# A change to a kernel

A Trainium2 kernel in raw Bass. Each change is traced through the code before it is run; then its result is given, and at the end why.

## The inputs

From the reference program:

~~~python
kernel_name = 'mk_adaln_attn_ffn_d1_seqx_r4_2ea6de'
~~~

The reference program's inputs, by name, type and shape:

~~~text
x: float32 [8, 256, 1024]
itok_B_0_23: int32 [8]
itok_B_3_7: int32 [8]
L0_cond_W: float32 [1024, 1024]
L0_cond_b: float32 [1024]
L0_cond_lora_As: float32 [32, 1024, 16]
L0_cond_lora_Bs: float32 [32, 16, 1024]
L0_attn_w_q: float32 [1024, 1024]
L0_attn_w_k: float32 [1024, 256]
L0_attn_w_v: float32 [1024, 256]
L0_attn_w_o: float32 [1024, 1024]
L0_cond2_weight: float32 [8, 1024, 1024]
L0_ffn_router_w: float32 [4, 1024]
L0_ffn_A: float32 [4, 16, 1024]
L0_ffn_B: float32 [4, 1024, 16]
~~~

## The kernel

This version passes the check below. Parts that the changes do not touch are left out, as marked.

~~~python
from contextlib import ExitStack
import numpy as np
import concourse.bass as bass
from concourse import mybir
P = 128
B, T, D = 8, 256, 1024
KT = D // P
H, G, HD = 32, 8, 32
HG = H // G
NKV = G * HD
NQKV = D + 2 * NKV
R = 16
LORA_SCALE = 2.0
E = 4
ER = E * R
EC = ER + E
FFN_SCALE = 4.0
T2 = 2 * T
PAIRS = B // 2
# ... lines 20 to 25 left out
AX = mybir.AxisListType
BLOCKS = ["k0", "q0", "q1", "q2", "q3", "k1", "q4", "q5", "q6", "q7", "v0", "v1"]
NB = len(BLOCKS)
CHUNKS = 3
CB = NB // CHUNKS
VB = BLOCKS.index("v0")
# ... lines 32 to 36 left out
def f(ap):
    return ap.bitcast(F32)
BASE = 16512
SMALL = BASE
WQ = SMALL + 1024
VW = WQ + VB * 2 * D * 4
E0 = WQ + NB * 2 * D * 4
R0 = E0 + KT * 4 * R * 4
R1 = R0 + 32768
R2 = R1 + 19968
# ... lines 47 to 49 left out
    def at(name, shape, dt, offset):
        return nc.alloc_sbuf_tensor_at(name, shape, dt, offset=offset)
    return at
def fold_stage(nc, sem, at, ctx, wq, v_hi, v_lo, id_sb, idx_sb, ones, W, Wqkv, bias, lora_BT, ident, idx, idx2_sb, idx2,
# ... lines 54 to 66 left out
    psF = ctx.enter_context(nc.psum_tensor("psF", [P, 8, 512], F32))
# ... lines 68 to 282 left out
SEQ_READ = [u for u in SEQ if u[0] != "r"]
NR = len(SEQ_READ)
SEQ_QK = [u for u in SEQ if u[0] in "qk"]
STEPS = 2 * G
N = PAIRS * STEPS
LAST = N - STEPS
# ... lines 289 to 293 left out
        u, _, ks = w.lstrip("+").partition(":")
        first, end = (int(v) for v in ks.split("-")) if ks else (0, KT)
# ... lines 296 to 307 left out
def attend_stage(nc, sem, at, ctx, wq, v_hi, v_lo, id_sb, idx_sb, ones, nmax, nmax_parts, before, ahead, xT, lora_A, b_scratch,
# ... lines 309 to 327 left out
    psP = ctx.enter_context(nc.psum_tensor("psP", [P, 2, 512], F32))
    psS = ctx.enter_context(nc.psum_tensor("psS", [P, 2, 512], F32))
    psT = ctx.enter_context(nc.psum_tensor("psT", [P, 2, 512], F32))
    psO = ctx.enter_context(nc.psum_tensor("psO", [P, 2, T], F32))
    psM = ctx.enter_context(nc.psum_tensor("psM", [P, 512], F32))
    x_landed = [sem(f"x_landed{k}") for k in range(KT)]
    x_hi_done, x_lo_done, x_used = sem("x_hi_done"), sem("x_lo_done"), sem("x_used")
    a_landed, a_hi_done, a_lo_done = sem("a_landed"), sem("a_hi_done"), sem("a_lo_done")
    filled, b_landed = sem("filled"), sem("b_landed")
    proj_done, proj_act, proj_dve = sem("proj_done"), sem("proj_act"), sem("proj_dve")
# ... lines 338 to 349 left out
    st.proj_done, st.proj_act, st.proj_dve, st.s_max = proj_done, proj_act, proj_dve, s_max
    st.exp_done, st.pv_done, st.o_copied, st.o_stored = exp_done, pv_done, o_copied, o_stored
    st.rden_stored, st.x_used = rden_stored, x_used
# ... lines 353 to 368 left out
    def invert(dve, p):
        dve.wait_ge(den_landed, 16 * (p + 1))
        if p:
            dve.wait_ge(rden_stored, 16 * p)
        dve.reciprocal(rden_sb[:], den_sb[:]).then_inc(rden_done, 1)
    def store_rden(sp, p):
        sp.wait_ge(rden_done, p + 1)
        sp.dma_start(pair_rows(rden_scratch, p), rden_sb[:]).then_inc(rden_stored, 16)
    def load_x(sp, p, k):
        if p:
            sp.wait_ge(x_used, KT * (p - 1) + k + 1)
        elif k < KT - 1:
            sp.wait_ge(before.w_used, k + 1)
        else:
            sp.wait_ge(before.tile_done, CHUNKS * KT)
        sp.dma_start(both(x_raw[:, k, 1]), xT[2 * p:2 * p + 2, :, k].rearrange("b p t -> p b t")).then_inc(x_landed[k], 16)
# ... lines 385 to 543 left out
        def step(n):
            p, s = n // STEPS, n % STEPS
            more = n < N and p + 1 < PAIRS
            for unit_ in soon(n, 0):
                if unit_[1][0] == "v" or unit_[1] == "q0":
                    evacuate(*unit_)
            if 1 <= n <= N:
                act.wait_ge(turned, n)
                nc.scalar.activation(nmax_rows[:, (n - 1) % 2], psM[0:16, 0:P], ACT.Copy).then_inc(rows_done, 1)
            if 2 <= n <= N + 1:
                exp(n - 2, 0)
                exp(n - 2, 1)
            if n >= 3:
                copy_o(n - 3)
            for unit_ in soon(n, 0):
                if unit_[1][0] != "v" and unit_[1] != "q0":
                    evacuate(*unit_)
            for unit_ in soon(n, 1):
                evacuate(*unit_)
            if more:
                for k in X_HI.get((s, 0), ()):
                    split_x_hi(act, p + 1, k)
            if 2 <= n <= N + 1:
                exp(n - 2, 2)
                exp(n - 2, 3)
            if more and s == 8:
                split_a_hi(act, p + 1)
            for unit_ in late(n):
                evacuate(*unit_)
            if more:
                for k in X_HI.get((s, 1), ()):
                    split_x_hi(act, p + 1, k)
            ahead.scalar(act, n)
# ... lines 577 to 625 left out
        def step(n):
            p, s = n // STEPS, n % STEPS
            more = n < N and p + 1 < PAIRS
            if n < N:
                maxima(n, 0)
                maxima(n, 1)
            if more:
                for k in X_LO.get((s, 0), ()):
                    split_x_lo(dve, p + 1, k)
            for unit_ in late(n - 1) if n else [(0, "q1")]:
                evacuate(*unit_)
            for unit_ in soon(n, 0):
                if unit_[1] != "q0":
                    evacuate(*unit_)
            ahead.vector(dve, n, 0)
            if n < N:
                maxima(n, 2)
                maxima(n, 3)
                split_maxima(n)
            if p and n < N and s == 6:
                invert(dve, p - 1)
            if more and s == 8:
                split_a_lo(dve, p + 1)
            if more:
                for k in X_LO.get((s, 1), ()):
                    split_x_lo(dve, p + 1, k)
            for unit_ in soon(n, 0):
                if unit_[1] == "q0":
                    evacuate(*unit_)
            for unit_ in soon(n, 1):
                evacuate(*unit_)
            ahead.vector(dve, n, 1)
# ... lines 658 to 662 left out
    def tensor(pe):
# ... lines 664 to 674 left out
        def turn_rows(p):
            free(p, "t")
            pe.wait_ge(proj_dve, read_unit(p, "v3") + 1)
            for t in range(TILES):
                mm = pe.transpose(psP[0:32, bank(p, "t"), t * P:(t + 1) * P],
# ... lines 680 to 685 left out
        def project(p, u, first, end):
# ... lines 687 to 690 left out
            for k in range(first, end):
                for n_, (w, part) in enumerate(((0, 0), (0, 1), (1, 0))):
                    mm = pe.matmul(out, wq[:, i, w, k * P:(k + 1) * P], x[:, k, part],
# ... lines 694 to 700 left out
        def project_v(p, t, first, end):
# ... lines 702 to 709 left out
            for k in range(first, end):
# ... lines 711 to 716 left out
                mm = pe.matmul(out[:, c * V0:c * V0 + NKV], x[:, k, 0, toks], v_lo[:, k], start=False, stop=(k == KT - 1),
# ... lines 718 to 720 left out
        def low_rank_v(p, c):
            free(p, f"r{c}")
            for t in range(2):
                toks = slice(c * T + t * P, c * T + (t + 1) * P)
                mm = pe.matmul(psP[:, bank(p, f"r{c}"), t * NKV:(t + 1) * NKV], u_stack[:, toks],
# ... lines 726 to 740 left out
        def scores(n, i):
            p, g, c, slot = where(n)
            hp, qt = i // 2, i % 2
            if i == 0:
# ... lines 745 to 747 left out
                pe.wait_ge(q_dup[slot], 16 * ((G * p + g) // QS + 1))
# ... lines 749 to 752 left out
            for j in range(2):
                mm = pe.matmul(psS[:, i % 2, j * T:(j + 1) * T], q_stack[0:96, slot, c, 2 * hp + j, qt * P:(qt + 1) * P],
                               k_stack[0:96, c, g], start=True, stop=True)
            mm.then_inc(s_done, 1)
# ... lines 757 to 766 left out
        def outputs(n):
# ... lines 768 to 778 left out
            for h in range(HG):
                mm = pe.matmul(psO[HD * h:HD * h + HD, 1], ones[:], p_sum[:, h * T:(h + 1) * T], start=True, stop=True)
            mm.then_inc(pv_done, 1)
        def turn(n):
# ... lines 783 to 785 left out
            pe.transpose(psM[0:16, 0:P], f(nmax_parts[:, n % 2]), id_sb[:]).then_inc(turned, 1)
        def step(n):
            if n < N:
                scores(n, 0)
                scores(n, 1)
            run_work(n, 0)
            if n >= 3:
                outputs(n - 3)
            if 1 <= n <= N:
                turn(n - 1)
            if 2 <= n <= N + 1:
                scores_t(n - 2, 0)
                scores_t(n - 2, 1)
            if n < N:
                scores(n, 2)
                scores(n, 3)
            run_work(n, 1)
            if 2 <= n <= N + 1:
                scores_t(n - 2, 2)
                scores_t(n - 2, 3)
        for u in ("v0", "v1", "v2", "v3", "t", "k0", "q0", "q1"):
            start_unit(0, u, 0, KT)
        for n in range(N + 3):
            step(n)
    st.ahead_sync, st.ahead_scalar, st.ahead_vector = ahead_sync, ahead_scalar, ahead_vector
    st.sync, st.gpsimd, st.scalar, st.vector, st.tensor = sync, gpsimd, scalar, vector, tensor
    st.load_den, st.invert, st.store_rden = load_den, invert, store_rden
# ... lines 813 to 821 stand in the diff
    ROWS_LOAD = {13: range(4), 16: range(4, 6)}
    WO_LOAD = {1: [0], 2: [1], 3: [2], 4: [3], 5: [4], 6: [5], 7: [6], 8: [7]}
    WO_FREE = ["q1", "q1", "q1", "q2", "q3", "k1", "q4", "q5"]
    WO_SPLIT = {3 + k: k for k in range(KT)}
# ... lines 826 to 850 stand in the diff
    psX = ctx.enter_context(nc.psum_tensor("psX", [P, 2, 512], F32))
# ... lines 852 to 858 stand in the diff
    cond_hi_done, cond_lo_done, cond_used = sem("cond_hi_done"), sem("cond_lo_done"), sem("cond_used")
    ra_hi_done, ra_lo_done = sem("ra_hi_done"), sem("ra_lo_done")
    fb_hi_done, fb_lo_done = sem("fb_hi_done"), sem("fb_lo_done")
    g_copied = sem("g_copied")
    gt_done, gt_copied = sem("gt_done"), sem("gt_copied")
    mid_done = sem("mid_done")
    chain = sem("chain")
    shifted, gate_exp = sem("shifted"), sem("gate_exp")
# ... lines 867 to 889 stand in the diff
            if s == -2:
                sp.wait_ge(before.proj_done, unit(PAIRS - 1, "v3") + 1)
                for i in range(2):
                    sp.wait_ge(before.o_stored[i], 32 * G)
                load_o(sp, 0)
            return
        for k in WO_LOAD.get(s, ()):
# ... lines 897 to 932 stand in the diff
            if KT * n + k >= RAW:
                pool.wait_ge(cond_used, KT * n + k - RAW + 1)
            pool.dma_start(cond_raw[k % RAW][:], cond2[bass.ds(slot, 1), k].rearrange("s p d -> (s p) d")
                           ).then_inc(cond_landed[k % RAW], 16)
# ... lines 937 to 978 stand in the diff
            act.wait_ge(cond_used, r - SPLIT + 1)
        nc.scalar.activation(cond_hi[:, r % SPLIT], cond_raw[r % RAW][:], ACT.Copy).then_inc(cond_hi_done, 1)
    def cond_row_lo(dve, r):
# ... lines 982 to 989 stand in the diff
                pe.wait_ge(ra_lo_done, 1)
                pe.wait_ge(before.s_max, 4 * N)
            else:
                pe.wait_ge(g_copied, n)
        for i, (a, w) in enumerate(((ra_hi, cond_hi[:, r % SPLIT]), (ra_hi, cond_lo[r % RAW]),
                                    (ra_lo, cond_hi[:, r % SPLIT]))):
            for half in range(2):
                mm = pe.matmul(psG[0:EC, half], a[:, k], w[:, half * 512:(half + 1) * 512],
                               start=(k == 0 and i == 0), stop=(k == KT - 1 and i == 2))
        mm.then_inc(cond_used, 1)
    def ahead_scalar(act, n):
        s = n - LAST
        if s in WO_SPLIT:
            k = WO_SPLIT[s]
            act.wait_ge(wo_landed[k], 16)
            nc.scalar.activation(wq[:, k, 0], wo_raw[:, k, 1], ACT.Copy).then_inc(wo_hi_done, 1)
        if s == 2:
            scale_hi(act, 0)
        if s == 13:
            act.wait_ge(const_landed, 16)
            nc.scalar.activation(ra_hi[:], ra_raw[:], ACT.Copy).then_inc(ra_hi_done, 1)
        for r in ROWS_HI.get(s, ()):
            cond_row_hi(act, r)
        if s == 15:
            scale_hi(act, 1)
    def ahead_vector(dve, n, part):
        s = n - LAST
        if part == 1 and s in (1, 2):
            normalise(dve, 0, slice(KT // 2 * (s - 1), KT // 2 * s), s == 2)
        if part == 1 and s in (3, 4):
# ... lines 1020 to 1026 stand in the diff
        if part == 1 and s == 14:
            normalise(dve, 1)
        for r in ROWS_LO.get((s, part), ()):
            cond_row_lo(dve, r)
        if part == 0 and s == 16:
            scale_lo(dve, 1)
    def ahead_gpsimd(pool, n):
        s = n - LAST
        if s in WO_SPLIT:
            k = WO_SPLIT[s]
            pool.wait_ge(wo_hi_done, k + 1)
            pool.tensor_tensor(wq[:, k, 1], wo_raw[:, k, 1], f(wq[:, k, 0]), ALU.subtract).then_inc(wo_lo_done, 1)
        if s == 13:
            pool.wait_ge(before.proj_done, PAIRS * NS)
        if s in ROWS_LOAD:
            load_cond(pool, 0, ROWS_LOAD[s])
# ... lines 1043 to 1251 stand in the diff
    return st
_INS = ["xT", "itok_A", "itok_C", "W", "bias", "lora_A", "lora_BT", "Wqkv", "Wo", "cond2", "RA", "ffn_B", "ident"]
def build(nc, a, outT):
    oT = nc.dram_tensor("o_scratch", (B, P, G, T), F32).ap()
    den_scratch = nc.dram_tensor("den_scratch", (B, HG, G, T), F32).ap()
    rden_scratch = nc.dram_tensor("rden_scratch", (B, HG, G, T), F32).ap()
    b_scratch = nc.dram_tensor("b_scratch", (2, P, NQKV), F32).ap()
    bb_scratch = nc.dram_tensor("bb_scratch", (2, NQKV), F32).ap()
    with ExitStack() as outer:
        def sem(name):
            return outer.enter_context(nc.semaphore(name))
        at = placer(nc)
        wq = at("wq", [P, NB, 2, D], F32R, WQ)
        v_hi, v_lo = at("v_hi", [P, KT, VC], F32R, VW), at("v_lo", [P, KT, NKV], F32R, VW + KT * VC * 4)
        id_sb = at("id_sb", [P, P], F32, SMALL)
        idx_a, idx_c = at("idx_a", [1, B], I32, SMALL + 512), at("idx_c", [1, B], I32, SMALL + 544)
        ones = at("ones", [P, HD], F32, SMALL + 608)
        nmax = at("nmax", [P, 2, HG, 2], F32, SMALL + 736)
        nmax_parts = at("nmax_parts", [P, 2, 2 * HG * 2], F32R, SMALL + 800)
        ahead = Stage()
        with ExitStack() as ctx:
            fold = fold_stage(nc, sem, at, ctx, wq, v_hi, v_lo, id_sb, idx_a, ones, a["W"], a["Wqkv"], a["bias"], a["lora_BT"],
                              a["ident"], a["itok_A"], idx_c, a["itok_C"], b_scratch, bb_scratch)
        with ExitStack() as ctx:
            attend = attend_stage(nc, sem, at, ctx, wq, v_hi, v_lo, id_sb, idx_a, ones, nmax, nmax_parts, fold, ahead, a["xT"],
                                  a["lora_A"], b_scratch, bb_scratch, oT, den_scratch, rden_scratch)
        with ExitStack() as ctx:
            finish = finish_stage(nc, sem, at, ctx, wq, id_sb, idx_c, attend, ahead, a["xT"], oT, rden_scratch, a["Wo"], a["cond2"],
# ... lines 1280 to 1306 left out
def kernel(x, itok_B_0_23, itok_B_3_7, L0_cond_W, L0_cond_b, L0_cond_lora_As, L0_cond_lora_Bs, L0_attn_w_q,
# ... lines 1308 to 1316 left out
        "xT": tiles(np.swapaxes(x, 1, 2)),
# ... lines 1318 to 1336 left out
    outT = nc.dram_tensor("outT", (B, P, KT, T), F32, kind="ExternalOutput").ap()
# ... lines 1338 to 1341 left out
~~~

## The check

Each version is built for the chip and then run in the instruction-level simulator with its race detector on. The run must end, and the outputs must be finite and agree with the reference within bounds. A version can fail by a data race, a semaphore race, a deadlock, NaN or inf, wrong values, a read of memory that it has not written, or a refusal by the build. The simulator fills memory that was never written with NaN and refuses most reads of bytes that still belong to an earlier tile.

## Change 1, to the kernel above

~~~diff
--- before.py
+++ after.py
@@ -813,9 +813,10 @@
     return st
 def finish_stage(nc, sem, at, ctx, wq, id_sb, idx_sb, before, ahead, xT, oT, rden_scratch, Wo, cond2, RA, ffn_B, outT):
     RAW, SPLIT = 4, 2
-    ROWS_AT = [[0], [1], [2], [3], [4], [5], [6, 7], []]
     YT = KT // 2
-    CH = 11
+    ROWS = 2 * KT
+    CH = 6
+    LASTP = PAIRS - 1
     ROWS_HI = {14: [0], 15: [1], 16: [2, 3], 17: [4], 18: [5]}
     ROWS_LO = {(15, 0): [0], (15, 1): [1], (16, 1): [2, 3], (17, 1): [4], (18, 1): [5]}
     ROWS_MULT = {(16, 0): 0, (16, 1): 1, (17, 1): 2, (18, 0): 3, (18, 1): 4}
@@ -826,25 +827,30 @@
     FIRST_TILES = {place: m for m, place in enumerate([(12, 0), (12, 1), (13, 0), (13, 1), (14, 0), (14, 1), (15, 0)])}
     st = Stage()
     wo_raw = at("wo_raw", [P, KT, 2, D], F32, WQ)
-    o_raw = at("o_raw", [P, 2, 2, KT, T], F32, WQ + KT * 2 * D * 4)
+    O_EVEN, O_ODD = WQ + KT * 2 * D * 4, R1 + 18688
+    o_raw = at("o_raw", [P, 2, 2, KT, T], F32, O_EVEN)
+    o_pair = [at(f"o_pair{i}", [P, 2, KT, 2, T], F32, offset) for i, offset in enumerate((O_EVEN, O_ODD))]
+    o_split = [at(f"o_split{i}", [P, 2, KT, 2, T], F32R, offset) for i, offset in enumerate((O_EVEN, O_ODD))]
     ra_raw = at("ra_raw", [P, KT, EC], F32, R0 + 28672)
     ra_hi, ra_lo = at("ra_hi", [P, KT, EC], F32R, E0 + 4096), at("ra_lo", [P, KT, EC], F32R, E0 + 6272)
-    x_sb = at("x_sb", [P, 2, KT, T], F32, R0 + 8192)
-    cond_at = [R1 + 6144, R1 + 10240, R1 + 14336, E0]
+    x_even = at("x_even", [P, YT, 2, 2, T], F32, R0 + 6400)
+    x_odd = [at(f"x_odd{j}", [P, 2, 2, T], F32, offset)
+             for j, offset in enumerate((R0 + 30976, R0 + 35072, R2 + 52736, R2 + 35584))]
+    cond_at = [R1 + 6400, R1 + 10496, R1 + 14592, E0]
     cond_raw = [at(f"cond_raw{i}", [P, D], F32, offset) for i, offset in enumerate(cond_at)]
     cond_lo = [at(f"cond_lo{i}", [P, D], F32R, offset) for i, offset in enumerate(cond_at)]
-    cond_hi = at("cond_hi", [P, SPLIT, D], F32R, R0 + 24576)
-    g_sb = at("g_sb", [EC, D], F32, R2 + 32768)
-    fb_raw = at("fb_raw", [P, D], F32, R2 + 36864)
-    fb_stack = at("fb_stack", [P, D], F32R, R2 + 40960)
-    g_t = at("g_t", [P, KT, EC], F32, R2 + 45056)
-    mid = at("mid", [P, 2, EC], F32, R2 + 47232)
-    shift, gate, losses = (at(name, [P, 2, E], F32, R2 + 51040 + 32 * i) for i, name in enumerate(("shift", "gate", "losses")))
-    top, gsum = (at(name, [P, 2], F32, R2 + 51136 + 32 * i) for i, name in enumerate(("top", "gsum")))
-    wins, chosen = at("wins", [P, 2, E - 1], F32, R2 + 51200), at("chosen", [P, E], F32, R2 + 51232)
-    beats, later = at("beats", [P, 2, E - 1, E], F32, R2 + 51264), at("later", [P, E - 1, E], F32, R2 + 51360)
-    gated = at("gated", [P, 2, P], F32, R2 + 47968)
-    gated_hi, gated_lo = at("gated_hi", [P, T], F32R, R2 + 48992), at("gated_lo", [P, T], F32R, R2 + 50016)
+    cond_hi = at("cond_hi", [P, SPLIT, D], F32R, R0 + 22784)
+    y_sb = [at(f"y_sb{j}", [P, 2, T], F32, offset) for j, offset in enumerate(cond_at)]
+    g_sb = at("g_sb", [EC, D], F32, R2 + 31488)
+    fb_raw = at("fb_raw", [P, D], F32, R2 + 35584)
+    fb_stack = at("fb_stack", [P, D], F32R, R2 + 39680)
+    g_t = [at(f"g_t{c}", [P, KT, EC], F32, R2 + 43776 + 2176 * c) for c in range(2)]
+    gated = [at(f"gated{c}", [P, 2, P], F32, R2 + 43776 + 2176 * c) for c in range(2)]
+    mid = [at(f"mid{c}", [P, 2, EC], F32, R2 + 44800 + 2176 * c) for c in range(2)]
+    gated_hi, gated_lo = at("gated_hi", [P, 2, T], F32R, R2 + 48128), at("gated_lo", [P, 2, T], F32R, R2 + 50176)
+    shift, gate, losses = (at(name, [P, 2, E], F32, R2 + 52224 + 32 * i) for i, name in enumerate(("shift", "gate", "losses")))
+    top, gsum = (at(name, [P, 2], F32, R2 + 52320 + 32 * i) for i, name in enumerate(("top", "gsum")))
+    beats = at("beats", [P, 2, E, E], F32, R2 + 52384)
     psW = ctx.enter_context(nc.psum_tensor("psW", [P, 2, 512], F32))
     psG = ctx.enter_context(nc.psum_tensor("psG", [P, 2, 512], F32))
     psY = ctx.enter_context(nc.psum_tensor("psY", [P, 2, 512], F32))
@@ -852,7 +858,8 @@
     wo_landed = [sem(f"wo_landed{i}") for i in range(KT)]
     wo_hi_done, wo_lo_done = sem("wo_hi_done"), sem("wo_lo_done")
     const_landed, fb_landed = sem("const_landed"), sem("fb_landed")
-    o_landed, x_landed = ([sem(f"{v}_landed_{c}") for c in range(2)] for v in "ox")
+    o_landed = [sem(f"o_landed_{c}") for c in range(2)]
+    x_landed = [sem(f"x2_landed{m}") for m in range(KT)]
     o_normal, o_hi_done, o_lo_done = sem("o_normal"), sem("o_hi_done"), sem("o_lo_done")
     wo_done, x2_done = sem("wo_done"), sem("x2_done")
     cond_landed = [sem(f"cond_landed{i}") for i in range(RAW)]
@@ -867,23 +874,36 @@
     gated_done, gated_turned = sem("gated_done"), sem("gated_turned")
     gated_hi_done, gated_lo_done = sem("gated_hi_done"), sem("gated_lo_done")
     y_done, y_added = sem("y_done"), sem("y_added")
+    z_done, z_copied, z_added = sem("z_done"), sem("z_copied"), sem("z_added")
     stored = sem("stored")
-    def o_part(c, part):
-        return wq[:, VB - 2 * c + part].rearrange("p w (k t) -> p (w k) t", t=T)
-    def o_land(c):
-        return o_raw[:, 1 - c, 1]
-    def rden_land(c):
-        return o_raw[:, 1 - c, 0]
+    def tile(p, m):
+        return KT * (p + 1) + m
+    HALF = tile(LASTP, KT - 1)
+    TILES_OF = [KT * (n + 1) if n < 2 else tile(n // 2 + 1, 0) for n in range(B - 2)] + [HALF + 1, HALF + 2]
+    def two(ap):
+        return ap.rearrange("p c t -> p (c t)")
+    def x_two(p, j):
+        return x_odd[j][:] if p % 2 else x_even[:, j]
+    def x_tile(p, m):
+        return x_two(p, m // 2)[:, m % 2]
+    def o_part(n, part):
+        if n < 2:
+            return wq[:, VB - 2 * n + part].rearrange("p w (k t) -> p (w k) t", t=T)
+        return o_split[n // 2 % 2][:, part, :, n % 2]
+    def o_land(n):
+        return o_raw[:, 1 - n, 1] if n < 2 else o_pair[n // 2 % 2][:, 1, :, n % 2]
+    def rden_land(n):
+        return o_raw[:, 1 - n, 0] if n < 2 else o_pair[n // 2 % 2][:, 0, :, n % 2]
     def load_o(sp, n):
-        if n >= 2:
-            sp.wait_ge(wo_done, KT * (n - 1))
+        if n >= 4:
+            sp.wait_ge(wo_done, tile(n // 2 - 1, 0))
         sp.wait_ge(before.rden_stored, 16 * (n // 2 + 1))
         for h in range(HG):
-            sp.dma_start(rden_land(n % 2)[HD * h:HD * h + HD], rden_scratch[n, h:h + 1].to_broadcast([HD, G, T])
+            sp.dma_start(rden_land(n)[HD * h:HD * h + HD], rden_scratch[n, h:h + 1].to_broadcast([HD, G, T])
                          ).then_inc(o_landed[n % 2], 16)
-        sp.dma_start(o_land(n % 2), oT[n]).then_inc(o_landed[n % 2], 16)
-    def load_x(sp, n):
-        sp.dma_start(x_sb[:, n % 2], xT[n]).then_inc(x_landed[n % 2], 16)
+        sp.dma_start(o_land(n), oT[n]).then_inc(o_landed[n % 2], 16)
+    def load_x(sp, p, m):
+        sp.dma_start(x_tile(p, m), xT[2 * p:2 * p + 2, :, m].rearrange("b p t -> p b t")).then_inc(x_landed[m], 16)
     def ahead_sync(sp, n, part):
         s = n - LAST
         if part == 0:
@@ -897,36 +917,51 @@
             sp.wait_ge(before.proj_done, unit(PAIRS - 1, WO_FREE[k]) + 1)
             sp.dma_start(wo_raw[:, k, 1], Wo[k * P:(k + 1) * P]).then_inc(wo_landed[k], 16)
         if s == 11:
-            sp.wait_ge(before.x_used, KT * (PAIRS - 1) + 4)
-            load_x(sp, 0)
+            sp.wait_ge(before.x_used, KT * (PAIRS - 1) + 6)
+            for m in range(4):
+                load_x(sp, 0, m)
         if s == 12:
             sp.wait_ge(before.proj_done, PAIRS * NS)
             sp.dma_start(ra_raw[:], RA).then_inc(const_landed, 16)
+            for m in range(4, KT):
+                load_x(sp, 0, m)
         if s == 13:
             load_o(sp, 1)
-            load_x(sp, 1)
     def sync(sp):
-        def store(n):
-            for j in range(YT):
-                sp.wait_ge(y_added, YT * n + j + 1)
-                sp.dma_start(outT[n, :, 2 * j:2 * j + 2], x_sb[:, n % 2, 2 * j:2 * j + 2]).then_inc(stored, 16)
+        def store(p):
+            for m in range(KT):
+                sp.wait_ge(y_added, KT * p + m + 1)
+                sp.dma_start(outT[2 * p:2 * p + 2, :, m].rearrange("b p t -> p b t"), x_tile(p, m)).then_inc(stored, 16)
+        def store_two(n, j):
+            sp.dma_start(outT[n, :, 2 * j:2 * j + 2], x_two(LASTP, j)[:, :, n % 2]).then_inc(stored, 16)
         sp.wait_ge(before.pv_done, N)
         sp.wait_ge(before.o_copied, N)
         for half in range(2):
             sp.dma_start(fb_raw[ER * half:ER * (half + 1)], ffn_B).then_inc(fb_landed, 16)
         before.load_den(sp, PAIRS - 1)
-        for n in range(B):
-            if 2 <= n + 1 < B:
-                load_o(sp, n + 1)
-            if n == 0:
-                before.store_rden(sp, PAIRS - 1)
-            if n:
-                store(n - 1)
-                if n + 1 < B:
-                    sp.wait_ge(stored, 16 * YT * n)
-                    load_x(sp, n + 1)
-        store(B - 1)
-        sp.wait_ge(stored, 16 * YT * B)
+        load_o(sp, 2)
+        before.store_rden(sp, PAIRS - 1)
+        load_o(sp, 3)
+        for m in range(KT):
+            if m == 6:
+                sp.wait_ge(fb_lo_done, 1)
+            load_x(sp, 1, m)
+        for p in range(1, PAIRS):
+            if p < LASTP:
+                for n in (2 * p + 2, 2 * p + 3):
+                    load_o(sp, n)
+            store(p - 1)
+            if p < LASTP:
+                sp.wait_ge(stored, 16 * KT * p)
+                for m in range(KT):
+                    load_x(sp, p + 1, m)
+        for n, j in ((B - 2, 0), (B - 2, 1), (B - 2, 2), (B - 1, 0), (B - 2, 3), (B - 1, 1), (B - 1, 2), (B - 1, 3)):
+            if n == B - 2:
+                sp.wait_ge(z_added, j + 1)
+            else:
+                sp.wait_ge(y_added, KT * LASTP + j + 1)
+            store_two(n, j)
+        sp.wait_ge(stored, 16 * (KT * LASTP + 2 * YT))
     def load_cond(pool, n, ks):
         slot = pool.value_load(idx_sb[0:1, n:n + 1], min_val=0, max_val=7)
         for k in ks:
@@ -937,42 +972,58 @@
     def gpsimd(pool):
         for n in range(B):
             load_cond(pool, n, range(6, KT) if n == 0 else range(KT))
+        for j in range(YT):
+            pool.wait_ge(z_copied, j + 1)
+            x = x_two(LASTP, j)[:, :, 0]
+            pool.tensor_tensor(x, x, y_sb[j][:], ALU.add).then_inc(z_added, 1)
     def normalise(dve, n, ks=slice(0, KT), done=True):
-        c = n % 2
-        dve.wait_ge(o_landed[c], 16 * (HG + 1) * (n // 2 + 1))
-        ins = dve.tensor_tensor(o_land(c)[:, ks], o_land(c)[:, ks], rden_land(c)[:, ks], ALU.mult)
+        dve.wait_ge(o_landed[n % 2], 16 * (HG + 1) * (n // 2 + 1))
+        ins = dve.tensor_tensor(o_land(n)[:, ks], o_land(n)[:, ks], rden_land(n)[:, ks], ALU.mult)
         if done:
             ins.then_inc(o_normal, 1)
     def scale_hi(act, n):
         act.wait_ge(o_normal, n + 1)
-        nc.scalar.activation(o_part(n % 2, 0), o_land(n % 2), ACT.Copy).then_inc(o_hi_done, 1)
+        nc.scalar.activation(o_part(n, 0), o_land(n), ACT.Copy).then_inc(o_hi_done, 1)
     def scale_lo(dve, n, ks=slice(0, KT), done=True):
         dve.wait_ge(o_hi_done, n + 1)
-        ins = dve.tensor_tensor(o_part(n % 2, 1)[:, ks], o_land(n % 2)[:, ks], f(o_part(n % 2, 0)[:, ks]), ALU.subtract)
+        ins = dve.tensor_tensor(o_part(n, 1)[:, ks], o_land(n)[:, ks], f(o_part(n, 0)[:, ks]), ALU.subtract)
         if done:
             ins.then_inc(o_lo_done, 1)
-    def residual(dve, n, m):
-        c = n % 2
-        if m == 0:
-            dve.wait_ge(x_landed[c], 16 * (n // 2 + 1))
-        dve.wait_ge(wo_done, KT * n + m + 1)
-        dve.tensor_tensor(x_sb[:, c, m], x_sb[:, c, m], psW[:, m % 2, 0:T], ALU.add).then_inc(x2_done, 1)
-    def w_o_tile(pe, n, m, ks):
-        out = psW[:, m % 2, 0:T]
-        if ks[0] == 0:
-            if n == 0 and m < 2:
-                pe.wait_ge(wo_lo_done, KT)
-                pe.wait_ge(o_lo_done, 1)
-                pe.wait_ge(before.proj_act, PAIRS * NR - 1 + m)
-                pe.wait_ge(before.proj_dve, PAIRS * NR - 1 + m)
-            else:
-                pe.wait_ge(x2_done, KT * n + m - 1)
+    def residual(dve, i):
+        if i < tile(1, 0):
+            p, m = 0, i % KT
+            x, w = x_tile(p, m)[:, i // KT], psW[:, i % 2, 0:T]
+        elif i < HALF:
+            p, m = i // KT - 1, i % KT
+            x, w = two(x_tile(p, m)), psW[:, i % 2]
+        else:
+            p, m = LASTP, KT - 1
+            x, w = x_tile(p, m)[:, i - HALF], psW[:, i % 2, 0:T]
+        if i < KT or tile(1, 0) <= i <= HALF:
+            dve.wait_ge(x_landed[m], 16 * (p + 1))
+        dve.wait_ge(wo_done, i + 1)
+        dve.tensor_tensor(x, x, w, ALU.add).then_inc(x2_done, 1)
+    def w_o_tile(pe, i, m, o, n, ks=range(KT)):
+        out = psW[:, i % 2, 0:n]
+        if ks[0] == 0 and i >= 2:
+            pe.wait_ge(x2_done, i - 1)
         for k in ks:
-            for i, (w, o) in enumerate(((0, 0), (0, 1), (1, 0))):
-                mm = pe.matmul(out, wq[:, k, w, m * P:(m + 1) * P], o_part(n % 2, o)[:, k],
-                               start=(k == 0 and i == 0), stop=(k == KT - 1 and i == 2))
+            for j, (w, part) in enumerate(((0, 0), (0, 1), (1, 0))):
+                mm = pe.matmul(out, wq[:, k, w, m * P:(m + 1) * P], o(part, k),
+                               start=(k == 0 and j == 0), stop=(k == KT - 1 and j == 2))
         if ks[-1] == KT - 1:
             mm.then_inc(wo_done, 1)
+    def one_tile(pe, n, m, ks=range(KT)):
+        if n == 0 and m < 2:
+            pe.wait_ge(wo_lo_done, KT)
+            pe.wait_ge(o_lo_done, 1)
+            pe.wait_ge(before.proj_act, PAIRS * NR - 1 + m)
+            pe.wait_ge(before.proj_dve, PAIRS * NR - 1 + m)
+        w_o_tile(pe, KT * n + m, m, lambda part, k: o_part(n, part)[:, k], T, ks)
+    def pair_tile(pe, p, m, ks=range(KT)):
+        w_o_tile(pe, tile(p, m), m, lambda part, k: two(o_split[p % 2][:, part, k]), T2, ks)
+    def half_tile(pe, c):
+        w_o_tile(pe, HALF + c, KT - 1, lambda part, k: o_split[LASTP % 2][:, part, k, c], T)
     def cond_row_hi(act, r):
         act.wait_ge(cond_landed[r % RAW], 16 * (r // RAW + 1))
         if r >= SPLIT:
@@ -982,8 +1033,8 @@
         dve.wait_ge(cond_hi_done, r + 1)
         dve.tensor_tensor(cond_lo[r % RAW][:], cond_raw[r % RAW][:], f(cond_hi[:, r % SPLIT]),
                           ALU.subtract).then_inc(cond_lo_done, 1)
-    def cond_row(pe, n, k):
-        r = KT * n + k
+    def cond_row(pe, r):
+        n, k = r // KT, r % KT
         pe.wait_ge(cond_lo_done, r + 1)
         if k == 0:
             if n == 0:
@@ -1020,7 +1071,7 @@
             scale_lo(dve, 0, slice(KT // 2 * (s - 3), KT // 2 * (s - 2)), s == 4)
         m = FIRST_TILES.get((s, 0) if part else (s - 1, 1))
         if m is not None:
-            residual(dve, 0, m)
+            residual(dve, m)
         if part == 1 and s == 13:
             dve.wait_ge(ra_hi_done, 1)
             dve.tensor_tensor(ra_lo[:], ra_raw[:], f(ra_hi[:]), ALU.subtract).then_inc(ra_lo_done, 1)
@@ -1043,209 +1094,306 @@
     def ahead_tensor(pe, n, part):
         m = FIRST_TILES.get((n - LAST, part))
         if m is not None:
-            w_o_tile(pe, 0, m, range(KT))
-        k = ROWS_MULT.get((n - LAST, part))
-        if k is not None:
-            cond_row(pe, 0, k)
+            one_tile(pe, 0, m)
+        r = ROWS_MULT.get((n - LAST, part))
+        if r is not None:
+            cond_row(pe, r)
+    def turned_at(n):
+        return psY if n % 2 else psX
     def scalar(act):
-        def cond_row(r):
-            cond_row_hi(act, r)
         def gates(n):
-            act.wait_ge(shifted, n)
+            act.wait_ge(shifted, n + 1)
             nc.scalar.activation(gate[:], shift[:], ACT.Exp).then_inc(gate_exp, 1)
         def gated_part(n):
-            act.wait_ge(gated_turned, n)
-            nc.scalar.activation(gated_hi[:], psX[:, 1, 0:T], ACT.Copy, scale=FFN_SCALE).then_inc(gated_hi_done, 1)
-        def batch(n):
-            if n:
-                gates(n)
-                cond_row(KT * n + 2)
-                cond_row(KT * n + 3)
-                gated_part(n)
-            for k in (4, 5, 6, 7) if n else (6, 7):
-                cond_row(KT * n + k)
-            if n and n + 1 < B:
-                scale_hi(act, n + 1)
-            if n == 0:
-                act.wait_ge(fb_landed, 32)
-                nc.scalar.activation(fb_stack[:], fb_raw[:], ACT.Copy).then_inc(fb_hi_done, 1)
+            act.wait_ge(gated_turned, n + 1)
+            nc.scalar.activation(gated_hi[:, n % 2], psX[:, n % 2, 0:T], ACT.Copy, scale=FFN_SCALE).then_inc(gated_hi_done, 1)
+        def copy_g(n):
             act.wait_ge(cond_used, KT * (n + 1))
             nc.scalar.activation(g_sb[:], psG[0:EC].rearrange("p a b -> p (a b)"), ACT.Copy).then_inc(g_copied, 1)
-            if n + 1 < B:
-                cond_row(KT * (n + 1))
-                cond_row(KT * (n + 1) + 1)
+        def turn_copies(n):
+            for half in range(2):
+                act.wait_ge(gt_done, 2 * n + half + 1)
+                nc.scalar.activation(g_t[n % 2][:, 4 * half:4 * half + 4],
+                                     turned_at(n)[:, half, 0:4 * EC].rearrange("p (k e) -> p k e", k=4),
+                                     ACT.Copy).then_inc(gt_copied, 1)
+        def first():
+            cond_row_hi(act, 6)
+            cond_row_hi(act, 7)
+            act.wait_ge(fb_landed, 32)
+            nc.scalar.activation(fb_stack[:], fb_raw[:], ACT.Copy).then_inc(fb_hi_done, 1)
+            copy_g(0)
+            cond_row_hi(act, KT)
+            cond_row_hi(act, KT + 1)
+            turn_copies(0)
+        def second():
+            gates(0)
+            for m in range(KT):
+                if m < 6:
+                    cond_row_hi(act, KT + m + 2)
+                if m == 3:
+                    scale_hi(act, 2)
+                if m == 5:
+                    scale_hi(act, 3)
+            copy_g(1)
+            for r in range(2):
+                cond_row_hi(act, ROWS + r)
+            turn_copies(1)
+            gates(1)
+        def pair(p):
+            a, b = 2 * p, 2 * p + 1
+            for m in range(KT - 1):
+                if m < 2:
+                    gated_part(a - 2 + m)
+                if m == 3:
+                    copy_g(a)
+                for r in range(2 * m + 2, 2 * m + 4):
+                    cond_row_hi(act, ROWS * p + r)
+                if m == 3:
+                    turn_copies(a)
+                if p < LASTP and m in (2, 4):
+                    scale_hi(act, a + 2 if m == 2 else b + 2)
+            copy_g(b)
+            if p < LASTP:
+                for r in range(2):
+                    cond_row_hi(act, ROWS * (p + 1) + r)
+                turn_copies(b)
+                gates(a)
+                gates(b)
+        def copy_y(j):
+            act.wait_ge(z_done, j + 1)
+            nc.scalar.activation(y_sb[j][:], z_bank(j).rearrange("p (m t) -> p m t", m=2), ACT.Copy).then_inc(z_copied, 1)
         act.wait_ge(before.pv_done, N)
         act.wait_ge(before.o_copied, N)
-        for n in range(B):
-            batch(n)
-        gates(B)
-        gated_part(B)
+        first()
+        second()
+        for p in range(1, PAIRS):
+            pair(p)
+        gates(B - 2)
+        turn_copies(B - 1)
+        gated_part(B - 2)
+        gates(B - 1)
+        copy_y(0)
+        copy_y(1)
+        gated_part(B - 1)
+        copy_y(2)
+        copy_y(3)
+    def z_bank(j):
+        return psY[:, j] if j < 2 else psW[:, j - 2]
+    def last_bank(j):
+        return psG[:, j] if j < 2 else psY[:, j - 2]
     def vector(dve):
-        def cond_row(r):
-            cond_row_lo(dve, r)
         def gates(n):
             done = [0]
+            middle = psX[:, n % 2, 0:2 * EC].rearrange("p (t e) -> p t e", t=2)
+            logit = mid[n % 2][:, :, ER:EC]
             def step(ins):
                 done[0] += 1
                 ins.then_inc(chain, 1)
-                dve.wait_ge(chain, CH * (n - 1) + done[0] + 1)
-            def wide(ap):
-                return ap.unsqueeze(2).to_broadcast([P, 2, E])
-            dve.wait_ge(mid_done, n)
-            step(dve.tensor_copy(mid[:], psX[:, 0, 0:2 * EC].rearrange("p (t e) -> p t e", t=2)))
-            logit = mid[:, :, ER:EC]
-            step(dve.tensor_reduce(top[:], logit, AX.X, ALU.max))
-            dve.tensor_tensor(shift[:], logit, wide(top[:]), ALU.subtract).then_inc(shifted, 1)
-            for i in range(E - 1):
-                ins = dve.tensor_tensor(beats[:, :, i], logit[:, :, i:i + 1].to_broadcast([P, 2, E]), logit, ALU.is_ge)
+                dve.wait_ge(chain, CH * n + done[0] + 1)
+            dve.wait_ge(mid_done, n + 1)
+            dve.tensor_reduce(top[:], middle[:, :, ER:EC], AX.X, ALU.max)
+            step(dve.tensor_copy(mid[n % 2][:], middle))
+            dve.tensor_tensor(shift[:], logit, top[:].unsqueeze(2).to_broadcast([P, 2, E]), ALU.subtract).then_inc(shifted, 1)
+            for i in range(E):
+                if i:
+                    ins = dve.tensor_tensor(beats[:, :, i, 0:i], logit[:, :, 0:i], logit[:, :, i:i + 1].to_broadcast([P, 2, i]),
+                                            ALU.is_lt)
+                if i < E - 1:
+                    ins = dve.tensor_tensor(beats[:, :, i, i + 1:E], logit[:, :, i:i + 1].to_broadcast([P, 2, E - 1 - i]),
+                                            logit[:, :, i + 1:E], ALU.is_ge)
             step(ins)
-            step(dve.tensor_tensor(beats[:], beats[:], later[:].unsqueeze(1).to_broadcast([P, 2, E - 1, E]), ALU.mult))
-            dve.tensor_reduce(wins[:], beats[:], AX.X, ALU.add)
             step(dve.tensor_reduce(losses[:], beats[:].rearrange("p t i j -> p t j i"), AX.X, ALU.add))
-            step(dve.tensor_tensor(losses[:, :, 0:E - 1], losses[:, :, 0:E - 1], wins[:], ALU.subtract))
-            step(dve.tensor_tensor(losses[:], losses[:], chosen[:].unsqueeze(1).to_broadcast([P, 2, E]), ALU.is_lt))
-            dve.wait_ge(gate_exp, n)
-            step(dve.tensor_tensor(gate[:], gate[:], losses[:], ALU.mult))
+            dve.wait_ge(gate_exp, n + 1)
+            step(dve.scalar_tensor_tensor(gate[:], losses[:], 1.5, gate[:], ALU.is_lt, ALU.mult))
             step(dve.tensor_reduce(gsum[:], gate[:], AX.X, ALU.add))
             step(dve.reciprocal(gsum[:], gsum[:]))
-            step(dve.tensor_tensor(gate[:], gate[:], wide(gsum[:]), ALU.mult))
+            assert done[0] == CH
             for t in range(2):
                 for copy in range(2):
-                    ins = dve.tensor_tensor(gated[:, t, copy * ER:(copy + 1) * ER].rearrange("p (e r) -> p e r", e=E),
-                                            mid[:, t, 0:ER].rearrange("p (e r) -> p e r", e=E),
-                                            gate[:, t].unsqueeze(2).to_broadcast([P, E, R]), ALU.mult)
-            assert done[0] == CH
+                    ins = dve.scalar_tensor_tensor(gated[n % 2][:, t, copy * ER:(copy + 1) * ER].rearrange("p (e r) -> p e r", e=E),
+                                                   mid[n % 2][:, t, 0:ER].rearrange("p (e r) -> p e r", e=E), gsum[:, t:t + 1],
+                                                   gate[:, t].unsqueeze(2).to_broadcast([P, E, R]), ALU.mult, ALU.mult)
             ins.then_inc(gated_done, 1)
         def gated_part(n):
-            dve.wait_ge(gated_hi_done, n)
-            dve.scalar_tensor_tensor(gated_lo[:], psX[:, 1, 0:T], FFN_SCALE, f(gated_hi[:]),
+            dve.wait_ge(gated_hi_done, n + 1)
+            dve.scalar_tensor_tensor(gated_lo[:, n % 2], psX[:, n % 2, 0:T], FFN_SCALE, f(gated_hi[:, n % 2]),
                                      ALU.mult, ALU.subtract).then_inc(gated_lo_done, 1)
-        def turn_copies(n):
-            for half in range(2):
-                dve.wait_ge(gt_done, 2 * n + half + 1)
-                dve.tensor_copy(g_t[:, 4 * half:4 * half + 4],
-                                psX[:, half, 0:4 * EC].rearrange("p (k e) -> p k e", k=4)).then_inc(gt_copied, 1)
-        def add_y(n, j):
-            c = (n - 1) % 2
-            dve.wait_ge(y_done, YT * (n - 1) + j + 1)
-            dve.tensor_tensor(x_sb[:, c, 2 * j:2 * j + 2], x_sb[:, c, 2 * j:2 * j + 2],
-                              psY[:, j % 2].rearrange("p (m t) -> p m t", m=2), ALU.add).then_inc(y_added, 1)
-        def batch(n):
-            if n:
-                gates(n)
+        def add_y(p, m):
+            dve.wait_ge(y_done, KT * p + m + 1)
+            x = two(x_tile(p, m))
+            dve.tensor_tensor(x, x, psY[:, m % 2], ALU.add).then_inc(y_added, 1)
+        def add_last(j):
+            dve.wait_ge(y_done, KT * LASTP + j + 1)
+            x = x_two(LASTP, j)[:, :, 1]
+            dve.tensor_tensor(x, x, last_bank(j).rearrange("p (m t) -> p m t", m=2), ALU.add).then_inc(y_added, 1)
+        def first():
+            cond_row_lo(dve, 6)
+            dve.memset(beats[:], 0.0).then_inc(chain, 1)
+            cond_row_lo(dve, 7)
+            residual(dve, KT - 1)
+            before.invert(dve, PAIRS - 1)
+            dve.wait_ge(fb_hi_done, 1)
+            dve.tensor_tensor(fb_stack[ER:P], fb_raw[ER:P], f(fb_stack[ER:P]), ALU.subtract).then_inc(fb_lo_done, 1)
+            cond_row_lo(dve, KT)
+            cond_row_lo(dve, KT + 1)
+        def second():
+            residual(dve, KT)
+            gates(0)
             for m in range(KT):
-                if m == 7 and n:
-                    turn_copies(n)
-                if n:
-                    residual(dve, n, m)
-                if m < 6 and (n or m >= 4):
-                    cond_row(KT * n + m + 2)
-                if m == 5 and n == 0:
-                    residual(dve, 0, KT - 1)
-                if m == 7 and n == 0:
-                    turn_copies(n)
-                if n == 0:
-                    if m == 1:
-                        for e in range(E):
-                            ins = dve.memset(chosen[:, e:e + 1], e - 1.5)
-                        for i in range(E - 1):
-                            dve.memset(later[:, i, 0:i + 1], 0.0)
-                            ins = dve.memset(later[:, i, i + 1:E], 1.0)
-                        ins.then_inc(chain, 1)
-                else:
-                    if m == 1:
-                        gated_part(n)
-                    if m in (2, 3):
-                        add_y(n, 2 * (m - 2))
-                        add_y(n, 2 * (m - 2) + 1)
-                if m == 3 and n and n + 1 < B:
-                    normalise(dve, n + 1)
-                if m == 6 and n and n + 1 < B:
-                    scale_lo(dve, n + 1)
-                if m == 6 and n == 0:
-                    before.invert(dve, PAIRS - 1)
-                if m == 6 and n == 0:
-                    dve.wait_ge(fb_hi_done, 1)
-                    dve.tensor_tensor(fb_stack[ER:P], fb_raw[ER:P], f(fb_stack[ER:P]),
-                                      ALU.subtract).then_inc(fb_lo_done, 1)
-            if n + 1 < B:
-                cond_row(KT * (n + 1))
-                cond_row(KT * (n + 1) + 1)
-        for n in range(B):
-            batch(n)
-        gates(B)
-        gated_part(B)
+                if m:
+                    residual(dve, KT + m)
+                if m < 6:
+                    cond_row_lo(dve, KT + m + 2)
+                if m in (2, 3):
+                    normalise(dve, m)
+                if m in (5, 6):
+                    scale_lo(dve, m - 3)
+            for r in range(2):
+                cond_row_lo(dve, ROWS + r)
+            gates(1)
+        def pair(p):
+            a, b = 2 * p, 2 * p + 1
+            for m in range(KT - 1):
+                residual(dve, tile(p, m))
+                if m < 2:
+                    gated_part(a - 2 + m)
+                for r in range(2 * m + 2, 2 * m + 4):
+                    cond_row_lo(dve, ROWS * p + r)
+                if 2 <= m < 6:
+                    add_y(p - 1, 2 * m - 4)
+                    add_y(p - 1, 2 * m - 3)
+                if p < LASTP and m in (1, 2):
+                    normalise(dve, a + m + 1)
+                if p < LASTP and m in (5, 6):
+                    scale_lo(dve, a + m - 3)
+            residual(dve, tile(p, KT - 1))
+            if p < LASTP:
+                for r in range(2):
+                    cond_row_lo(dve, ROWS * (p + 1) + r)
+                gates(a)
+                gates(b)
+        first()
+        second()
+        for p in range(1, PAIRS):
+            pair(p)
+        gates(B - 2)
+        residual(dve, HALF + 1)
+        gated_part(B - 2)
+        gates(B - 1)
+        gated_part(B - 1)
         for j in range(YT):
-            add_y(B, j)
+            add_last(j)
     def tensor(pe):
         def turn_g(n):
             if n == 0:
                 pe.wait_ge(before.o_copied, N)
+            elif n % 2 and n > 1:
+                pe.wait_ge(y_added, KT * (n // 2))
             pe.wait_ge(g_copied, n + 1)
             for half in range(2):
                 for k in range(4):
                     kk = 4 * half + k
-                    mm = pe.transpose(psX[:, half, k * EC:(k + 1) * EC], g_sb[:, kk * P:(kk + 1) * P],
+                    mm = pe.transpose(turned_at(n)[:, half, k * EC:(k + 1) * EC], g_sb[:, kk * P:(kk + 1) * P],
                                       id_sb[0:EC, 0:EC])
                 mm.then_inc(gt_done, 1)
-        def middle(n):
+        def middle(n, ts=range(2)):
+            c = n % 2
             pe.wait_ge(gt_copied, 2 * n + 2)
+            for t in ts:
+                for k in range(KT):
+                    if t == 0 and k >= KT - 2:
+                        pe.wait_ge(x2_done, TILES_OF[n] - (KT - 1 - k))
+                    mm = pe.matmul(psX[:, c, t * EC:(t + 1) * EC], x_tile(n // 2, k)[:, c, t * P:(t + 1) * P], g_t[c][:, k],
+                                   start=(k == 0), stop=(k == KT - 1))
+            if ts[-1] == 1:
+                mm.then_inc(mid_done, 1)
+        def turn_gated(n):
+            pe.wait_ge(gated_done, n + 1)
             for t in range(2):
-                for k in range(KT):
-                    if t == 0 and k == KT - 1:
-                        pe.wait_ge(x2_done, KT * (n + 1))
-                    mm = pe.matmul(psX[:, 0, t * EC:(t + 1) * EC], x_sb[:, n % 2, k, t * P:(t + 1) * P], g_t[:, k],
-                                   start=(k == 0), stop=(k == KT - 1))
-            mm.then_inc(mid_done, 1)
-        def turn_gated(n):
-            pe.wait_ge(gated_done, n)
-            for t in range(2):
-                mm = pe.transpose(psX[:, 1, t * P:(t + 1) * P], gated[:, t], id_sb[:])
+                mm = pe.transpose(psX[:, n % 2, t * P:(t + 1) * P], gated[n % 2][:, t], id_sb[:])
             mm.then_inc(gated_turned, 1)
-        def y_tile(n, j):
+        def y_tile(p, m):
+            if m == 0:
+                pe.wait_ge(gated_lo_done, 2 * p + 2)
+                if p == 0:
+                    pe.wait_ge(fb_lo_done, 1)
+            if KT * p + m >= 2:
+                pe.wait_ge(y_added, KT * p + m - 1)
+            for i, g in enumerate((gated_hi, gated_lo)):
+                mm = pe.matmul(psY[:, m % 2], fb_stack[:, m * P:(m + 1) * P], two(g[:]), start=(i == 0), stop=(i == 1))
+            mm.then_inc(y_done, 1)
+        def y_two(n, j, out, done):
             if j == 0:
-                pe.wait_ge(gated_lo_done, n)
-                if n == 1:
-                    pe.wait_ge(fb_lo_done, 1)
-            if j >= 2 or n > 1:
-                pe.wait_ge(y_added, YT * (n - 1) + j - 1)
+                pe.wait_ge(gated_lo_done, n + 1)
             for m in (2 * j, 2 * j + 1):
                 for i, g in enumerate((gated_hi, gated_lo)):
-                    mm = pe.matmul(psY[:, j % 2, (m % 2) * T:(m % 2 + 1) * T], fb_stack[:, m * P:(m + 1) * P], g[:],
+                    mm = pe.matmul(out[:, m % 2 * T:(m % 2 + 1) * T], fb_stack[:, m * P:(m + 1) * P], g[:, n % 2],
                                    start=(i == 0), stop=(i == 1))
-            mm.then_inc(y_done, 1)
+            mm.then_inc(done, 1)
         def first():
-            cond_row(pe, 0, 5)
-            w_o_tile(pe, 0, KT - 1, range(KT))
-            cond_row(pe, 0, 6)
-            cond_row(pe, 0, 7)
+            cond_row(pe, 5)
+            one_tile(pe, 0, KT - 1)
+            cond_row(pe, 6)
+            cond_row(pe, 7)
             pe.wait_ge(o_lo_done, 2)
-            w_o_tile(pe, 1, 0, range(KT))
+            one_tile(pe, 1, 0)
             turn_g(0)
             middle(0)
-        def batch(n):
-            pe.wait_ge(o_lo_done, n + 1)
-            for m in range(KT):
-                if m == 7:
-                    w_o_tile(pe, n, m, range(4))
-                    turn_g(n)
-                    w_o_tile(pe, n, m, range(4, KT))
-                elif n > 1 or m:
-                    w_o_tile(pe, n, m, range(KT))
-                for k in ROWS_AT[m]:
-                    cond_row(pe, n, k)
-                if m == 1:
-                    turn_gated(n)
-                if m in (2, 3):
-                    y_tile(n, 2 * (m - 2))
-                    y_tile(n, 2 * (m - 2) + 1)
-            middle(n)
+        def second():
+            cond_row(pe, KT)
+            for m in range(1, KT - 1):
+                one_tile(pe, 1, m)
+                cond_row(pe, KT + m)
+            cond_row(pe, KT + 7)
+            one_tile(pe, 1, KT - 1, range(4))
+            turn_g(1)
+            one_tile(pe, 1, KT - 1, range(4, KT))
+            middle(1)
+        def pair(p):
+            a, b = 2 * p, 2 * p + 1
+            pe.wait_ge(o_lo_done, b + 1)
+            for m in range(KT - 1):
+                if m == 4:
+                    pair_tile(pe, p, m, range(4))
+                    turn_g(a)
+                    pair_tile(pe, p, m, range(4, KT))
+                else:
+                    pair_tile(pe, p, m)
+                cond_row(pe, ROWS * p + 2 * m)
+                cond_row(pe, ROWS * p + 2 * m + 1)
+                if m < 2:
+                    turn_gated(a - 2 + m)
+                elif m < 6:
+                    y_tile(p - 1, 2 * m - 4)
+                    y_tile(p - 1, 2 * m - 3)
+            if p < LASTP:
+                pair_tile(pe, p, KT - 1, range(4))
+                cond_row(pe, ROWS * p + 14)
+                cond_row(pe, ROWS * p + 15)
+                pair_tile(pe, p, KT - 1, range(4, KT))
+                turn_g(b)
+                middle(a)
+                middle(b)
         first()
-        for n in range(1, B):
-            batch(n)
-        turn_gated(B)
+        second()
+        for p in range(1, PAIRS):
+            pair(p)
+        half_tile(pe, 0)
+        cond_row(pe, ROWS * LASTP + 14)
+        cond_row(pe, ROWS * LASTP + 15)
+        middle(B - 2)
+        half_tile(pe, 1)
+        turn_g(B - 1)
+        middle(B - 1, range(1))
+        turn_gated(B - 2)
+        middle(B - 1, range(1, 2))
         for j in range(YT):
-            y_tile(B, j)
+            y_two(B - 2, j, z_bank(j), z_done)
+        turn_gated(B - 1)
+        for j in range(YT):
+            if j >= 2:
+                pe.wait_ge(z_copied, j - 1)
+            y_two(B - 1, j, last_bank(j), y_done)
     ahead.sync, ahead.gpsimd, ahead.scalar, ahead.vector = ahead_sync, ahead_gpsimd, ahead_scalar, ahead_vector
     ahead.tensor = ahead_tensor
     st.sync, st.gpsimd, st.scalar, st.vector, st.tensor = sync, gpsimd, scalar, vector, tensor
~~~

### Trace

1. Hunks in order.
- Constants: `ROWS = 16`, `CH = 6`, `LASTP = 3`.
- Layout: `o_pair`/`o_split` at `O_EVEN` and `O_ODD`; `x_even`, `x_odd`, `cond_at`, `cond_hi`, `y_sb`, doubled `g_t`/`gated`/`mid`, new `beats`.
- Semaphores: `x_landed` becomes one per tile m; `z_done`, `z_copied`, `z_added` are new.
- Helpers: `tile`, `HALF = 39`, `TILES_OF`, `o_part`, `o_land`, `rden_land`, and `load_o` and `load_x` by pair.
- `ahead_sync`, `sync`, `gpsimd` (adds the last even batch), `residual`, `w_o_tile`, `cond_row`.
- ScalarE, VectorE and TensorE bodies are rewritten in pairs. psX/psY take the turned rows; psW/psY/psG take the final products.

2. Addresses. WQ = 17536, E0 = 115840, R0 = 117888, R1 = 150656, R2 = 170624. `O_EVEN` = 83072, and 32768 bytes end at E0. `O_ODD` = 169344 and ends at 202112 = R2+31488, where `g_sb` starts. `x_even` spans R0+6400 to R0+22784, where `cond_hi` starts; `cond_hi` ends at R0+30976, where `x_odd[0]` starts. `x_odd[1]` ends at R1+6400 = `cond_at[0]`, and `cond_at[2]` ends at R1+18688 = `O_ODD`. `beats` ends at R2+52512, and `x_odd[2]` runs from R2+52736 to R2+56832 = 227456. The 224 KiB end is 229376, leaving 1920 bytes. It fits. The placement of the attend buffers, `den_sb` and `rden_sb` among them, is left out.

3. `x_odd[3]` shares R2+35584 with `fb_raw`. `if m == 6: sp.wait_ge(fb_lo_done, 1)` precedes tiles 6 and 7, and `fb_lo_done` follows both readers of `fb_raw`. `ra_raw` lies under `cond_hi` slot 1. Row 1 is written at s = 15 after `turned`, which needs VectorE's `split_maxima` of s = 14, after its `ra_lo` read. Closed.

4. `mid[c]` and `gated[c]` overlay `g_t[c]`. `gates(n)` waits `mid_done, n + 1`, so the readers of `g_t[c]` are finished. The next write, `turn_copies(n+2)`, needs `gt_done` from a `turn_g(n+2)` issued after `turn_gated(n)`: for p = 1, m = 4 against m = 0, and the end of the pair against m = 1. The Trainium skill (TensorE page) says matmuls complete in program order, so this holds.

5. The gate chain: copy, beats, losses, gate, gsum, reciprocal make 6 steps = `CH`. The memset gives 1, so the first wait is for 2. Diagonals of `beats` stay 0. For j < i the test is `is_lt`, for j > i `is_ge`, so ties favour the lower index. `losses < 1.5` keeps the top two, and `gsum` enters the last product. The values agree.

6. PSUM. `turn_g(1)` writes psY after `g_copied` 2, which follows ScalarE's last exp reads. `turn_g(3)` waits `y_added` 8, `turn_g(5)` 16, `turn_g(7)` 24. `turn_g(a)` into psX at m = 4 follows `y_tile(p-1, 0)`, which waited `gated_lo_done, 2p`. At the end, psY and psW for batch 6 are free by `gt_copied` 16 and `x2_done` 41. psG for batch 7 is free by `g_copied` 8, and psY again by `z_copied` 1 and 2. No bank conflict appears.

7. Could the tail deadlock? `residual(39)` gives `x2_done` 40, which `middle(6)` needs at k = 7. Then come gates(6), `turn_copies(7)`, `residual(40)`, `middle(7)` t = 0 with `x2_done` 41, `turn_gated(6)`, t = 1, and gates(7). ScalarE runs gates(6), turn_copies(7), gated_part(6), gates(7), copy_y(0), copy_y(1), gated_part(7), in an order the others can feed. `stored` totals 24 + 8 = 32 DMAs, matching `KT * LASTP + 2 * YT`. No cycle.

8. `o_landed`. `load_o(4)` adds to `o_landed[0]` while `normalise(2)` waits for 160. It waits `wo_done` 16; tile 15 needs `x2_done` 14, so `residual(13)` (m = 5) has completed, after `normalise(2)` and `(3)` at m = 2, 3. `load_o(6)` waits `wo_done` 24, hence `residual(21)`, after normalise(4) and (5) at m = 1, 2. Each old wait has passed before new increments can exist.

9. `x_landed`: is the same true of each `x_landed[m]`? Increments are 16 per `load_x(sp, p, m)`, and the wait is `dve.wait_ge(x_landed[m], 16 * (p + 1))` in `residual`. Pair 0 to pair 1: tile 6 of pair 0 is added at s = 15, before the `cond_row_lo` of row 1 that PE consumes before `pv_done` reaches N. Tile 7 is added in VectorE's `first()` before `fb_lo_done`. Both waits are past when `load_x(1, m)` issues.

10. Pair 1 to pair 2. SP at p = 1 runs `load_o` 4 and 5, `store(0)`, `sp.wait_ge(stored, 16 * KT * p)` = 128, then `load_x(sp, 2, m)` for all eight m. `store(0)` needs `y_added` 8. VectorE's `pair(1)` has `if 2 <= m < 6: add_y(p - 1, 2 * m - 4); add_y(p - 1, 2 * m - 3)`, so `y_added` is 8 at m = 5. `residual(dve, tile(1, 6))` (i = 22), holding the wait `x_landed[6] >= 32`, comes only at m = 6, and i = 23 for `x_landed[7]` later still. SP may thus issue `load_x(2, 6)` and `load_x(2, 7)` while VectorE has not passed those waits.

11. Does another line prove that `load_x(1, 6)` landed first? SP never waits on `x_landed`. `y_tile(0, 7)` follows `pair_tile(1, 5)`, which waits only `x2_done` 20. `stored` 128 concerns other DMAs. Shared queue order does not help: the DMA page of the Trainium skill says completion is not FIFO per issuing engine, and that two DMAs in flight sharing a semaphore let the later one fill the earlier one's count. `x_landed[6]` stands at 16; 32 can be reached by a mix of pair 1's and pair 2's increments. The residual could then read `x_odd[3]` before its load lands.

12. The same recurs at p = 2: `load_x(3, 6)` follows `y_added` 16, reached at m = 5 of `pair(2)`, before the residuals of tiles 6 and 7 wait for 48. Tiles 0 to 5 are covered because their residuals precede the last `add_y` on VectorE.

13. Weighing. Layout, PSUM order, gate arithmetic and tail progress hold on printed lines, apart from the hidden attend addresses. The unclosed place is `x_landed[6]` and `x_landed[7]`: an ordering fault on paper even if the older load lands long before in simulated time, so values would likely be right. A race detector working from ordering is expected to report that different increments can meet the wait. The forecast is a semaphore race.

Verdict before the run: it fails with a semaphore race (chance of passing: 17 in 100).

### Result

The version passed the check. It also gave the right result on a Trainium2 chip.

## Why change 1 passed

A near version failed with a data race:

~~~text
RaceCondition: Single-core race (core 0)
READ(x_even_98) without proper synchronization with prior op WRITE(x_even_98) which is DVE instruction #795, but this READ is only synchronized with DVE instructions through #793.
Prior Instruction I-5259 : DVE TensorTensor wait:S[wo_done]>=15 out=[dt.float32@x_even_98_set+3328:[[4096, 128], [1, 256]]] in=[dt.float32@x_even_98_set+3328:[[4096, 128], [1, 256]], dt.float32@psW_set:[[1024, 128], [1, 256]]] op=AluOpType.add  update:S[x2_done]++1
[cut]
~~~

From that version to this one:

~~~diff
--- before.py
+++ after.py
@@ -1302,6 +1302,6 @@
             for t in ts:
                 for k in range(KT):
-                    if t == 0 and k == KT - 1:
-                        pe.wait_ge(x2_done, TILES_OF[n])
+                    if t == 0 and k >= KT - 2:
+                        pe.wait_ge(x2_done, TILES_OF[n] - (KT - 1 - k))
                     mm = pe.matmul(psX[:, c, t * EC:(t + 1) * EC], x_tile(n // 2, k)[:, c, t * P:(t + 1) * P], g_t[c][:, k],
                                    start=(k == 0), stop=(k == KT - 1))
~~~

The place most easily broken is PE's reading of x tiles in `middle`. `w_o_tile` waits `x2_done, i - 1`, so before tile 15 PE knows of 14 adds, through i = 13. `middle(1)` then reads tiles 14 and 15. This version waits `TILES_OF[n] - (KT - 1 - k)` from `k >= KT - 2`: 15 at k = 6, 16 at k = 7. For n = 2 the values are 23 and 24, for n = 6 they are 39 and 40, for n = 7 they are 40 and 41.

The near version waited only at k = 7. Its message names the add with `wo_done>=15`, i = 14, at offset 3328 = 3·1024 + 256: tile 6, second batch. The unordered reader is likely the k = 6 matmul of `middle(1)`.

The reuse of `x_landed[6]` and `x_landed[7]` also holds. `sp.wait_ge(stored, 16 * KT * p)` precedes `load_x(sp, p + 1, m)`. Those stores follow the older loads on SP's queue, and both kinds have 128 partitions slowest, so k = 16. The DMA page says an increment lands only after every earlier write from that SDMA engine. A full 128, later 256, thus puts the older loads and their increments before the new ones. That the simulator orders them for this reason is likely, not shown.

The trace in hindsight. Step 11 went wrong: "`stored` 128 concerns other DMAs". It cited the warnings that completion is not FIFO per issuing engine and that DMAs in flight together can fill one count. It left out the same page's rule on strongly ordered increments. The FIFO warning concerns a later k = 1 DMA. Here `rearrange("b p t -> p b t")` and `x_tile(p, m)` give 128 partitions on both sides, so each store increments from all 16 engines after the older load's writes. The two loads are therefore never in flight together, and no mix of their increments can meet the wait for 32. Step 12 falls the same way with `stored` at 256, and with them step 13's ordering fault on paper and its forecast of a semaphore race. Step 10's sequence is correct: SP may issue the new load before VectorE passes `residual` 22. The old increments have arrived by then.

The trace never tested the changed wait `TILES_OF[n] - (KT - 1 - k)` against what `w_o_tile` already guarantees. Step 7 used its values only for progress, though the near version shows this is where ordering breaks.

To carry over. When a load semaphore is reused before its consumer has waited, check whether a full wait on later DMAs of the same queue, spread over all 16 engines, already proves the older load landed. When a reader trails a producer by several tiles, compare each index read with the count the reader has waited for.
